# A change to a kernel

A Trainium2 kernel in raw Bass. Each change is traced through the code before it is run; then its result is given, and at the end why.

## The inputs

From the reference program:

~~~python
kernel_name = 'mk_macaron_d1_jaxref_r4_0318c1'
_drawn_inputs = setup_inputs
def setup_inputs(seed: int=0):
    np.random.seed(seed)
    _w = jnp.asarray
    def _L0_attn_setup():
        import jax, jax.numpy as jnp
        import numpy as np
        NUM_HEADS = 16
        ROPE_BASE = 10000.0
        QK_GAIN_INIT = 12.0
        EPS = 1e-06
        ROPE_MASK = jnp.asarray(np.tile([1.0, 0.0], NUM_HEADS // 2), dtype=jnp.float32)
        def _rope_cos_sin(seqlen, head_dim, dtype):
            half = head_dim // 2
            inv_freq = ROPE_BASE ** (-jnp.arange(0, half, dtype=jnp.float32) / half)
            theta = jnp.arange(seqlen, dtype=jnp.float32)[:, None] * inv_freq[None, :]
            return (jnp.cos(theta).astype(dtype), jnp.sin(theta).astype(dtype))
        def _apply_rope(t, cos, sin):
            d2 = t.shape[-1] // 2
            t1, t2 = (t[..., :d2], t[..., d2:])
            c = cos[None, :, None, :]
            s = sin[None, :, None, :]
            return jnp.concatenate([t1 * c - t2 * s, t1 * s + t2 * c], axis=-1)
        def _unit_norm(t):
            return t * jax.lax.rsqrt(jnp.sum(t * t, axis=-1, keepdims=True) + EPS)
        key = jax.random.key(seed)
        k0, k1, k2 = jax.random.split(key, 3)
        B, S, Dm = (2, 512, 512)
        x = jax.random.normal(k0, (B, S, Dm), dtype=jnp.float32)
        w_qkv = jax.random.normal(k1, (Dm, 3 * Dm), dtype=jnp.float32) * Dm ** (-0.5)
        w_out = jax.random.normal(k2, (Dm, Dm), dtype=jnp.float32) * Dm ** (-0.5)
        q_gain = jnp.full((NUM_HEADS,), QK_GAIN_INIT, dtype=jnp.float32)
        return {'x': x, 'w_qkv': w_qkv, 'w_out': w_out, 'q_gain': q_gain}
    _L0_attn_in = _L0_attn_setup()
    def _L0_ffn_setup():
        import jax, jax.numpy as jnp
        import numpy as np
        DIM_IN = 512
        DIM_HIDDEN = 2048
        key = jax.random.key(seed)
        k_x, k_g, k_u, k_d = jax.random.split(key, 4)
        s_in = 1.0 / np.sqrt(DIM_IN)
        s_hid = 1.0 / np.sqrt(DIM_HIDDEN)
        x = jax.random.normal(k_x, (4, 512, DIM_IN), dtype=jnp.float32)
        w_gate = jax.random.uniform(k_g, (DIM_HIDDEN, DIM_IN), jnp.float32, -s_in, s_in)
        w_up = jax.random.uniform(k_u, (DIM_HIDDEN, DIM_IN), jnp.float32, -s_in, s_in)
        w_down = jax.random.uniform(k_d, (DIM_IN, DIM_HIDDEN), jnp.float32, -s_hid, s_hid)
        return {'x': x, 'w_gate': w_gate, 'w_up': w_up, 'w_down': w_down}
    _L0_ffn_in = _L0_ffn_setup()
    _d = {'L0_attn_x': _L0_attn_in['x'], 'L0_attn_w_qkv': _L0_attn_in['w_qkv'], 'L0_attn_w_out': _L0_attn_in['w_out'], 'L0_attn_q_gain': _L0_attn_in['q_gain'], 'L0_ffn_w_gate': _L0_ffn_in['w_gate'], 'L0_ffn_w_up': _L0_ffn_in['w_up'], 'L0_ffn_w_down': _L0_ffn_in['w_down']}
    _x0 = _d['L0_attn_x']
    _d['L0_attn_x'] = jax.random.normal(jax.random.fold_in(jax.random.key(seed), 1), (8, 512, 512), dtype=_x0.dtype)
    del _x0
    return _d
def setup_inputs(seed=0):
    import zlib
    import numpy as np
    out = dict(_drawn_inputs(seed))
    spreads = {'L0_attn_q_gain': (12.0, 0.2)}
    factors = {}
    for name, (base, spread) in spreads.items():
        noise = np.random.default_rng([zlib.crc32(name.encode()), seed]).standard_normal(out[name].shape)
        drawn = base * np.exp(spread * noise) if base else spread * noise
        out[name] = jnp.asarray(drawn.astype(out[name].dtype))
    for name, factor in factors.items():
        out[name] = (out[name] * factor).astype(out[name].dtype)
    return out
~~~

## The kernel

This version passes the check below. Parts that the changes do not touch are left out, as marked.

~~~python
import concourse.bass as bass
from concourse import mybir
from concourse.alu_op_type import AluOpType as ALU
ACT = mybir.ActivationFunctionType
AX_X = mybir.AxisListType.X
RMAX = bass.bass_isa.ReduceOp.max
F32, F16, BF16, I32 = mybir.dt.float32, mybir.dt.float16, mybir.dt.bfloat16, mybir.dt.int32
P = 128
B, S, D, H = 8, 512, 512, 16
HD = D // H
HID = 2048
KC = D // P
TT = S // P
HC = HID // P
HH = H // 2
TH = S // 2
QKV_UNITS = ((0, 2, 3, 3, 2), (1, 2, 3, 3, 2))
GH = 4
ST = 3 * HD
MR = 2 * GH
VW = 2 * HD + 2
YW = 2 * HD + 1
SW = P * TT * (TT + 1) // 2
LN_EPS, QK_EPS = 1e-5, 1e-6
LEAST = 2.0 ** -60
MASKED = -1e36
EXP_BITS = 0x7F800000
LN2 = 0.6931471805599453
def build(nc, x, w_qkv, w_out, q_gain, w_gate, w_up, w_down, rope, out):
    def sb(name, cols, dt):
        return nc.alloc_sbuf_tensor(name, [P, cols], dt)
    WG = sb("WG", 2 * KC * HID, F16)[:, :].rearrange("p (s k n) -> p s k n", s=2, k=KC)
    WU = sb("WU", 2 * KC * HID, F16)[:, :].rearrange("p (s k n) -> p s k n", s=2, k=KC)
    WD = sb("WD", 2 * HC * D, F16)[:, :].rearrange("p (s k n) -> p s k n", s=2, k=HC)
    WQ = sb("WQ", 2 * KC * 3 * D, F16)[:, :].rearrange("p (s k n) -> p s k n", s=2, k=KC)
    WO = sb("WO", 2 * KC * D, F16)[:, :].rearrange("p (s k n) -> p s k n", s=2, k=KC)
    at, place = 0, {}
# ... lines 38 to 43 left out
    def words(name, first=0, n=None):
        a, size = place[name]
        n = size - first if n is None else n
        assert first + n <= size
        return arena[:, a + first:a + first + n]
    def halves(name, first=0, n=None):
        return words(name, first, n).bitcast(F16)
# ... lines 51 to 53 left out
    XT = [halves(n).rearrange("p (s k n) -> p s k n", s=2, k=KC) for n in ("xt", "xt2")]
    YT = [halves(n, 0, 2 * S).rearrange("p (s k n) -> p s k n", s=2, k=2) for n in ("yt", "xt")]
    QT = halves("qt").rearrange("p (h n) -> p h n", h=HH)
    KT = halves("kt").rearrange("p (h n) -> p h n", h=HH)
    V = halves("v").rearrange("p (t h c) -> p t h c", t=TT, h=HH)
    P32 = words("work", 0, SW)
    PHI = halves("work", SW, SW // 2)
    PLO = halves("work", SW + SW // 2, SW // 2)
# ... lines 62 to 66 left out
    STK = halves("work", 5 * D, HH * ST).rearrange("p (h c) -> p h c", h=2 * HH)
    fH = [words("ffn", TH * i, TH) for i in range(2)]
    HP = [[halves("ffn", 2 * TH + TH * q + TH // 2 * i, TH // 2) for q in range(2)] for i in range(2)]
    RAW = [arena[:, 2048 * (i + 1):2048 * (i + 2)].rearrange("p (i d) -> p i d", i=4) for i in range(4)]
    WD32 = arena[:, 2048:2048 + HC * D]
    assert place["v"][0] >= 2048 + HC * D and at - KC * 3 * D >= place["work"][0]
    RAWQ = arena[:, at - KC * 3 * D:at].rearrange("p (k n) -> p k n", k=KC)
    WDflat, WQflat = WD.rearrange("p s k n -> p (s k n)").bitcast(F32), WQ.rearrange("p s k n -> p (s k n)").bitcast(F32)
    RAWD = [WDflat[:, HID * i:HID * (i + 1)] for i in range(4)]
    RAWO = WQflat[:, 0:KC * D]
# ... lines 77 to 111 left out
    psum = nc.alloc_psum_tensor("psum", [P, 8 * 512], F32)
    def ps(b, a=0, n=512):
        return psum[:, b * 512 + a:b * 512 + a + n]
    def ps16(b):
        return psum[:, b * 512:(b + 1) * 512].bitcast(F16)
    def turn_bank(u, t):
        return 2 if t % 2 and u != 2 else 3
    QSEG = {3: 0, 2: 512, 0: 896, 1: 1024}
    KSEG = {0: 0, 1: 512, 3: 896, 2: 1024}
    QBANKS, KBANKS = ((3,), (2, 0), (1,)), ((0,), (1, 3), (2,))
    PCOLS = (slice(0, 512), slice(512, SW))
# ... lines 123 to 129 left out
    s = {n: nc.alloc_semaphore(n) for n in names.split()}
    def per(eng, it, ahead):
        def wait(name, n, k, batch=0):
            eng.wait_ge(s[name], it * n + (ahead + batch) * n + k)
        return wait
    def per_step(wait, fill):
        place_of = {fi: j for j, fi in enumerate(stream(fill))}
        def step(name, f, i, back=0):
            j = place_of[f, i] - back
            if fill is not False:
                wait(name, 2 * STEPS, j + 1 - STEPS)
            elif j >= 0:
                wait(name, 2 * STEPS, j + 1)
        return step
    STEPS = 2 * HC
    AHEAD = 2
    def stream(fill):
        first = [(0, i) for i in range(STEPS)] if fill is not None else []
        second = [(1, i) for i in range(STEPS)] if fill is not False else []
        return second[:AHEAD] + first + second[AHEAD:]
    def ffn_units(steps, j):
# ... lines 151 to 154 left out
        if 1 <= j <= n:
            units[0] = units[0] + [("gated",) + steps[j - 1]]
            units[1] = units[1] + [("parts",) + steps[j - 1]]
        if down and down[0][2] % HC == HC - 1:
            units[2] = units[2] + [("residual", down[0][1], down[0][2] // HC)]
        if j >= n:
            units = [sum(units, [])]
        return [u for u in units if u]
    def order(fill):
# ... lines 164 to 171 left out
        def point():
            o.extend(sum(units.pop(0), []))
        if fill:
            (g0, u0), (a0, g1, u1), (d0, g2, u2) = (units.pop(0) for _ in range(3))
            o += [("norm", 3, 2), ("stats", 0, 0)] + g0 + [("turn", 3, 2), ("norm", 3, 3), ("stats", 0, 1), ("split", 3, 2)]
            o += u0 + [("turn", 3, 3), ("norm", 0, 0), ("split", 3, 3)] + a0 + g1
            o += [("turn", 0, 0), ("norm", 0, 1), ("split", 0, 0)] + u1
            o += [("turn", 0, 1)] + d0 + [("split", 0, 1)] + g2 + u2
        else:
            o += [("stats", 0, 0), ("stats", 0, 1), ("norm", 0, 0), ("turn", 0, 0), ("norm", 0, 1), ("split", 0, 0),
                  ("turn", 0, 1), ("split", 0, 1)]
            point()
        late = {0: [("stats", 0, 2)], 1: [("norm", 0, 2), ("turn", 0, 2), ("stats", 0, 3)],
                2: [("split", 0, 2), ("norm", 0, 3), ("turn", 0, 3)], 3: [("split", 0, 3)],
                HC + 2: [("stats", 1, 0)], HC + 3: [("norm", 1, 0), ("turn", 1, 0), ("stats", 1, 1)], HC + 4: [("split", 1, 0)],
                HC + 5: [("norm", 1, 1), ("turn", 1, 1)], HC + 6: [("split", 1, 1)]}
        if not fill:
            late.update({4: [("magnitude", 0, 0)], 5: [("magnitude", 0, 1)], 6: [("magnitude", 0, 2)],
                         7: [("magnitude", 0, 3)], 8: [("magnitude", 1, 0)], 10: [("scales", 0, 0)], 12: [("weights", 1, 0)],
                         14: [("weights", 0, 0)], 15: [("weights", 0, 1)], 16: [("weights", 0, 2)], 17: [("weights", 0, 3)]})
        for i in range(STEPS + 2):
            if i:
                point()
            o += late.get(i, [])
        pieces = sum(units, [])
        def some(n=1):
            for _ in range(n):
                if len(pieces) > 1:
                    o.extend(pieces.pop(0))
        some(2)
        o += [("stats", 1, 2), ("stats", 1, 3)]
        some(1)
        for hf in range(2):
            turns = []
            for t in range(TT + 1):
                if t < TT:
                    o.append(("qkv", hf, t))
                o += turns
                turns = []
                if t < TT and not fill:
                    o.append(("qkv out", hf, t))
                if t:
                    o.append(("unit", hf, t - 1))
                if hf == 0 and t == 0:
                    o += [("norm", 1, 2), ("turn", 1, 2), ("norm", 1, 3), ("split", 1, 2)]
                if t < TT and fill:
                    o.append(("qkv out", hf, t))
                elif t == TT:
                    some(2)
                if t == 0:
                    o += [("y turn", 0, 1)] if hf else []
                    some()
                    o += [] if hf else [("turn", 1, 3), ("split", 1, 3)]
                if t:
                    o.append(("stack", hf, t - 1))
                some(QKV_UNITS[hf][t])
                if t:
                    turns = [("stack turn", hf, t - 1), ("stack out", hf, t - 1)]
                if fill or t == TT:
                    o += turns
                    turns = []
            some()
            for h in range(GH):
                o += [("scores max", hf, h), ("row max", hf, h)]
                if h == GH - 1:
                    o.append(("maxima", hf, 0))
                some()
            o.append(("max rows", hf, 0))
            some()
            for h in range(HH):
                o.append(("scores", hf, h))
                if h:
                    o += [("values", hf, h - 1), ("y out", hf, h - 1)]
                o.append(("exp", hf, h))
                some()
                if h == GH + 1:
                    o.append(("y turn", hf, 0))
                if h < GH:
                    some()
                    o += [("scores max", hf, GH + h), ("row max", hf, GH + h)]
# ... lines 252 to 269 left out
        return o
    def run(stages, fill):
        for name, a, b in order(fill):
            if name in stages:
                stages[name](a, b)
    with nc.Block() as block:
        @block.sync
        def _(sp):
            def half_of(batch, th):
                return batch[th * TH:(th + 1) * TH, :].rearrange("(t p) d -> p t d", p=P)
# ... lines 280 to 303 left out
            for th in range(2):
                sp.wait_ge(s[f"stored{th}"], 16 * B)
        @block.gpsimd
        def _(pool):
            n = [0]
            def link(ins):
                n[0] += 1
                ins.then_inc(s["pool_pro"], 1)
                pool.wait_ge(s["pool_pro"], n[0])
            for m in (ident, ident16, identb, maskq, maskk):
                link(nc.gpsimd.memset(m[:, :], 0.0))
            link(nc.gpsimd.memset(mhalf[:, :], -0.5))
            link(nc.gpsimd.memset(mst[:, :], 0.0))
            link(nc.gpsimd.memset(halves("v"), 1.0))
            for m in (ident, ident16, identb):
                link(nc.gpsimd.affine_select(out=m[:, :], in_=m[:, :], compare_op=ALU.not_equal, fill=1.0,
                                             base=0, pattern=[[-1, P]], channel_multiplier=1))
            link(nc.gpsimd.affine_select(out=maskq[:, :], in_=maskq[:, :], compare_op=ALU.is_ge, fill=MASKED,
                                         base=0, pattern=[[-1, P]], channel_multiplier=1))
            nc.gpsimd.affine_select(out=maskk[:, :], in_=maskk[:, :], compare_op=ALU.is_ge, fill=MASKED,
                                    base=0, pattern=[[1, P]], channel_multiplier=-1).then_inc(s["c_made"], 1)
            pool.wait_ge(s["gmax_in"], 1)
            nc.gpsimd.partition_all_reduce(gall[:, 0:1], gmax[:, 0:1], P, RMAX).then_inc(s["gmax_all"], 1)
            pool.wait_ge(s["wd_lo"], 4)
            kr = KT[ST:ST + MR, :, :]
            link(nc.gpsimd.memset(kr, 4096.0))
            krv = KT[ST:ST + MR, :, :].rearrange("p (a g) n -> p a g n", g=GH)
            link(nc.gpsimd.affine_select(out=krv, in_=krv, compare_op=ALU.is_ge, fill=0.0, base=0,
                                         pattern=[[0, 2], [-2, GH], [0, S]], channel_multiplier=1))
            nc.gpsimd.affine_select(out=krv, in_=krv, compare_op=ALU.is_ge, fill=0.0, base=1,
                                    pattern=[[0, 2], [2, GH], [0, S]], channel_multiplier=-1).then_inc(s["sel_done"], 1)
            pool.wait_ge(s["sel_done"], 1)
            def batch(it, ahead, fill):
                wait = per(pool, it, ahead)
                turns = [0]
                def stats(u, t):
                    wait("var_ready", 12, 4 * u + t + 1)
                    nc.gpsimd.tensor_tensor(rstd[:, t:t + 1], var2[:, t:t + 1], mhalf[:, 0:1], ALU.pow).then_inc(s["rstd_ready"], 1)
                def qkv_out(hf, t):
                    i, c = hf * TT + t, slice(16 * (t % 2), 16 * (t % 2) + 16)
                    wait("ssq_ready", 8, i + 1)
                    nc.gpsimd.tensor_tensor(rn[:, c], ss2[:, c], mhalf[:, :], ALU.pow).then_inc(s["r_ready"], 1)
                def rotate(hf, t):
                    i = hf * TT + t
                    wait("qn_done", 8, i + 1)
                    ev = qn[t % 2].rearrange("p (e o c) -> p e o c", o=2, c=HD)[:, :, 0, :]
                    U = ropeU.rearrange("p (e c) -> p e c", c=HD)
                    W = ropeV.rearrange("p (e c) -> p e c", c=HD)
                    hw = HD // 2
                    def table(a, w):
                        return ropev[:, t, a:a + w].unsqueeze(1).broadcast_to([P, HH, w])
                    nc.gpsimd.tensor_tensor(U, ev, table(0, HD), ALU.mult)
                    nc.gpsimd.tensor_tensor(W[:, :, 0:hw], ev[:, :, hw:HD], table(HD, hw), ALU.mult)
                    turns[0] += 1
                    nc.gpsimd.tensor_tensor(W[:, :, hw:HD], ev[:, :, 0:hw], table(HD + hw, hw), ALU.mult).then_inc(s["pool_chain"], 1)
                    wait("pool_chain", 8, turns[0])
                    nc.gpsimd.tensor_tensor(ev, U, W, ALU.add).then_inc(s["rope_done"], 1)
                def scales(*_):
                    pool.wait_ge(s["gmax_in"], 3)
                    nc.gpsimd.partition_all_reduce(gall[:, 1:3], gmax[:, 1:3], P, RMAX).then_inc(s["gmax_all"], 1)
                run({"stats": stats, "qkv out": qkv_out, "unit": rotate, "scales": scales}, fill)
            batch(0, 0, False)
            with pool.Fori(0, B - 1) as it:
                batch(it, 1, True)
        @block.scalar
        def _(act):
            def scale_rows(j):
                act.wait_ge(s["wsent"], j + 1)
                for i in range(4):
                    c, r = 4 * j + i, RAW[j % 4][:, i, :]
                    ins = nc.scalar.activation(r, r, ACT.Copy, scale=wscale[:, c:c + 1])
                ins.then_inc(s["wscaled"], 1)
            scale_rows(0)
            for j in range(8):
                if j + 1 < 8:
                    scale_rows(j + 1)
                act.wait_ge(s["w_tr"], j + 1)
                W = WG if j < 4 else WU
                for k in range(KC):
                    nc.scalar.activation(W[:, 0, k, (j % 4) * 512:(j % 4 + 1) * 512], ps((j % 2) * 4 + k), ACT.Copy).then_inc(s["w_hi"], 1)
            act.wait_ge(s["scales"], 1)
            for q in range(4):
                nc.scalar.activation(WD[:, 0, 4 * q:4 * q + 4, :], WD32[:, 2048 * q:2048 * (q + 1)].rearrange("p (k n) -> p k n", n=D),
                                     ACT.Copy, scale=gscale[:, 0:1]).then_inc(s["wd_hi"], 1)
            def batch(it, ahead, fill):
                wait = per(act, it, ahead)
                step = per_step(wait, fill)
                def split(u, t):
                    if u < 3:
                        wait("xt_ps", 12, 4 * u + t + 1)
                    else:
                        wait("xt_ps", 12, 8 + t + 1, -1)
                    nc.scalar.activation(XT[u // 2][:, 0, :, t * P:(t + 1) * P], ps(turn_bank(u, t)).rearrange("p (k n) -> p k n", k=KC), ACT.Copy).then_inc(s["xt_hi"], 1)
                def qkv_out(hf, t):
                    i, b2 = hf * TT + t, t % 2
                    wait("qk_ps", 8, i + 1)
                    if t >= 2:
                        wait("st_lo", 8, i - 1)
                    nc.scalar.activation(qn[b2], ps(0), ACT.Square, scale=unscale[:, 1:2]).then_inc(s["sq_done"], 1)
                    nc.scalar.activation(qs[b2], ps(0), ACT.Copy, scale=unscale[:, 1:2]).then_inc(s["qs_done"], 1)
                    wait("v_ps", 8, i + 1)
                    nc.scalar.activation(V[:, t, :, HD:2 * HD], ps(1, 0, 256).rearrange("p (h c) -> p h c", c=HD),
                                         ACT.Copy, scale=2.0 ** -17).then_inc(s["vhi_done"], 1)
                def stack(hf, t):
                    i = hf * TT + t
                    wait("rope_done", 8, i + 1)
                    if t:
                        wait("kt_ps", 8, i)
                    q3 = qn[t % 2].rearrange("p (h c) -> p h c", c=HD)
                    nc.scalar.activation(STK[:, :, 0:HD], q3, ACT.Copy)
                    nc.scalar.activation(STK[:, 0:HH, HD:2 * HD], q3[:, 0:HH, :], ACT.Copy)
                    nc.scalar.activation(STK[:, HH:2 * HH, 2 * HD:ST], q3[:, HH:2 * HH, :], ACT.Copy).then_inc(s["st_hi"], 1)
                def stack_out(hf, t):
                    wait("qt_ps", 8, hf * TT + t + 1)
                    nc.scalar.activation(QT[0:ST, :, t * P:(t + 1) * P], ps16(2)[0:ST, :].rearrange("p (h n) -> p h n", h=HH),
                                         ACT.Copy).then_inc(s["qt_ev"], 1)
                def max_rows(hf, g):
                    wait("mt_ps", 4, hf * 2 + g + 1)
                    nc.scalar.activation(QT[ST:ST + MR, g * GH, :], ps16(3)[ST:ST + MR, 0:S], ACT.Copy).then_inc(s["mt_copied"], 1)
                def exp(hf, h):
                    k = hf * HH + h
                    for m, c in enumerate(PCOLS):
                        wait("s2_ps", 32, 2 * k + m + 1)
                        if k:
                            wait("plo_done", 32, 2 * k - 1 + m)
                        nc.scalar.activation(P32[:, c], ps(0, 0, SW)[:, c], ACT.Exp, bias=lnbias[:, 0:1], scale=hscale[:, k:k + 1])
                    if k:
                        wait("pv_ps", 16, k)
                    for c in PCOLS:
                        nc.scalar.activation(PHI[:, c], ps(0, 0, SW)[:, c], ACT.Exp, bias=lnbias[:, 0:1],
                                             scale=hscale[:, k:k + 1]).then_inc(s["phi_done"], 1)
                def y_turn(hf, g):
                    k = hf * 2 + g
                    wait("yt_ps", 4, k + 1)
                    nc.scalar.activation(YT[hf][:, 0, g, :], ps(3), ACT.Copy).then_inc(s["yt_hi"], 1)
                def gated(f, i):
                    step("gu_ps", f, i)
                    step("h_lo", f, i, 2)
                    nc.scalar.activation(fH[i % 2], ps(4 + i % 2, 0, TH), ACT.Tanh, scale=tscale[:, i % HC:i % HC + 1]).then_inc(s["tanh_done"], 1)
                def parts(f, i):
                    step("gated", f, i)
                    step("down_done", f, i, 2)
                    nc.scalar.activation(HP[i % 2][0], fH[i % 2], ACT.Copy).then_inc(s["h_hi"], 1)
                def weights(out_, k):
                    if out_:
                        act.wait_ge(s["scales"], 2)
                        nc.scalar.activation(WO[:, 0], RAWO.rearrange("p (k n) -> p k n", k=KC), ACT.Copy, scale=gscale[:, 2:3]).then_inc(s["pro_hi"], 1)
                    else:
                        act.wait_ge(s["pro_lo"], 1)
                        nc.scalar.activation(WQ[:, 0, k], RAWQ[:, k], ACT.Copy, scale=gscale[:, 1:2]).then_inc(s["pro_hi"], 1)
# ... lines 454 to 461 left out
        def _(dve):
            V_ = nc.vector
            n = [0]
            def link(ins):
                n[0] += 1
                ins.then_inc(s["dve_pro"], 1)
                dve.wait_ge(s["dve_pro"], n[0])
            def power_of_two(out, in_):
                link(V_.tensor_scalar(out, in_, LEAST, None, ALU.max))
                link(V_.tensor_scalar(out.bitcast(I32), out.bitcast(I32), EXP_BITS, None, ALU.bitwise_and))
# ... lines 472 to 479 left out
            def w_scales(j):
                c = slice(4 * j, 4 * j + 4)
                dve.wait_ge(s[f"raw{j % 4}"], 16 * (j // 4 + 1))
                link(V_.tensor_reduce(wmax[:, c], RAW[j % 4], AX_X, ALU.max, apply_absolute_value=True))
                power_of_two(wpow[:, c], wmax[:, c])
                link(V_.reciprocal(wrec[:, c], wpow[:, c]))
                V_.tensor_scalar(wscale[:, c], wrec[:, c], 2.0 ** 13, None, ALU.mult).then_inc(s["wsent"], 1)
            w_scales(0)
            w_scales(1)
            for j in range(8):
                if j + 2 < 8:
                    w_scales(j + 2)
                W = WG if j < 4 else WU
# ... lines 493 to 506 left out
            V_.tensor_reduce(gmax[:, 0:1], WD32, AX_X, ALU.max, apply_absolute_value=True).then_inc(s["gmax_in"], 1)
            dve.wait_ge(s["gmax_all"], 1)
            power_of_two(gpow[:, 0:1], gall[:, 0:1])
            link(V_.reciprocal(grec[:, 0:1], gpow[:, 0:1]))
            link(V_.tensor_scalar(unscale[:, 0:1], gpow[:, 0:1], 2.0 ** -14, None, ALU.mult))
            V_.tensor_scalar(gscale[:, 0:1], grec[:, 0:1], 2.0 ** 13, None, ALU.mult).then_inc(s["scales"], 1)
            dve.wait_ge(s["scales"], 1)
            for q in range(4):
                dve.wait_ge(s["wd_hi"], q + 1)
                V_.scalar_tensor_tensor(out=WD[:, 1, 4 * q:4 * q + 4, :].rearrange("p k n -> p (k n)"), in0=WD32[:, 2048 * q:2048 * (q + 1)], scalar=gscale[:, 0:1],
                                        in1=WD[:, 0, 4 * q:4 * q + 4, :].rearrange("p k n -> p (k n)"), op0=ALU.mult, op1=ALU.subtract).then_inc(s["wd_lo"], 1)
            pro_link = link
            LINKS = 3 * TT * 2 + 2 * TT * 2 + 4 + H * 2
            def batch(it, ahead, fill):
                wait = per(dve, it, ahead)
                step = per_step(wait, fill)
                n = [0]
                def link(ins):
                    n[0] += 1
                    ins.then_inc(s["dve_chain"], 1)
                    wait("dve_chain", LINKS, n[0])
                def stats(u, t):
                    src = (xa, xa, xb)[u]
                    if u == 0:
                        wait(f"x_in{t // 2}", 16, 16)
                    else:
                        wait(f"x{u}_done", TT, t + 1)
                    n[0] += 1
                    V_.bn_stats(stat[:, 6 * t:6 * t + 6], src[:, t, :]).then_inc(s["dve_chain"], 1)
                    wait("dve_chain", LINKS, n[0])
                    V_.memset(carrier[:, 4 * u + t:4 * u + t + 1], 0.0)
                    link(V_.bn_aggr(mv[:, 2 * t:2 * t + 2], stat[:, 6 * t:6 * t + 6]))
                    V_.tensor_scalar(var2[:, t:t + 1], mv[:, 2 * t + 1:2 * t + 2], LN_EPS, 2.0 ** -18, ALU.add, ALU.mult).then_inc(s["var_ready"], 1)
                def norm(u, t):
                    src = (xa, xa, xb, xb)[u]
                    k, batch = (4 * u + t, 0) if u < 3 else (8 + t, -1)
                    wait("rstd_ready", 12, k + 1, batch)
                    if k >= 2 or fill is not False:
                        wait("xt_ps", 12, k - 1, batch)
                    if t % 2 and u == 2:
                        wait("s2_ps", 32, 32)
                    V_.tensor_scalar(xn[t % 2], src[:, t, :], mv[:, 2 * t:2 * t + 1], rstd[:, t:t + 1], ALU.subtract, ALU.mult).then_inc(s["xn_done"], 1)
                def split(u, t):
                    if u < 3:
                        wait("xt_hi", 12, 4 * u + t + 1)
                    else:
                        wait("xt_hi", 12, 8 + t + 1, -1)
                    c = slice(t * P, (t + 1) * P)
                    V_.tensor_tensor(XT[u // 2][:, 1, :, c], ps(turn_bank(u, t)).rearrange("p (k n) -> p k n", k=KC), XT[u // 2][:, 0, :, c], ALU.subtract).then_inc(s["xt_lo"], 1)
                def gated(f, i):
                    g, u = ps(4 + i % 2, 0, TH), ps(4 + i % 2, TH, TH)
                    step("tanh_done", f, i)
                    V_.scalar_tensor_tensor(out=fH[i % 2], in0=fH[i % 2], scalar=1.0, in1=g, op0=ALU.add, op1=ALU.mult).then_inc(s["a_done"], 1)
                    step("a_done", f, i)
                    V_.scalar_tensor_tensor(out=fH[i % 2], in0=fH[i % 2], scalar=2.0 ** -50, in1=u, op0=ALU.mult, op1=ALU.mult).then_inc(s["gated"], 1)
                def parts(f, i):
                    step("h_hi", f, i)
                    V_.tensor_tensor(HP[i % 2][1], fH[i % 2], HP[i % 2][0], ALU.subtract).then_inc(s["h_lo"], 1)
                def residual(f, th):
                    step("down_done", f, HC * (th + 1) - 1)
                    dst, name = ((xa, "x1_done"), (xb, "out_ready"))[f]
                    for t in (2 * th, 2 * th + 1):
                        V_.scalar_tensor_tensor(out=dst[:, t, :], in0=ps(6 * f + t % 2), scalar=unscale[:, 0:1], in1=dst[:, t, :],
                                                op0=ALU.mult, op1=ALU.add).then_inc(s[name], 1)
                def qkv_out(hf, t):
                    i, c = hf * TT + t, slice(16 * (t % 2), 16 * (t % 2) + 16)
                    wait("sq_done", 8, i + 1)
                    link(V_.tensor_reduce(ss[:, c], qn[t % 2].rearrange("p (h c) -> p h c", c=HD), AX_X, ALU.add))
                    V_.tensor_scalar(ss2[:, c], ss[:, c], QK_EPS, 2.0 ** -24, ALU.add, ALU.mult).then_inc(s["ssq_ready"], 1)
                    wait("vhi_done", 8, i + 1)
                    V_.scalar_tensor_tensor(out=V[:, t, :, 0:HD], in0=ps(1, 0, 256).rearrange("p (h c) -> p h c", c=HD), scalar=2.0 ** -17,
                                            in1=V[:, t, :, HD:2 * HD], op0=ALU.mult, op1=ALU.subtract).then_inc(s["vlo_done"], 1)
                def unit(hf, t):
                    i, b2 = hf * TT + t, t % 2
                    wait("r_ready", 8, i + 1)
                    wait("qs_done", 8, i + 1)
                    link(V_.tensor_tensor(rn[:, 16 * b2:16 * b2 + HH], rn[:, 16 * b2:16 * b2 + HH], gain[:, 4 * H + hf * HH:4 * H + (hf + 1) * HH], ALU.mult))
                    V_.tensor_tensor(qn[b2].rearrange("p (h c) -> p h c", c=HD), qs[b2].rearrange("p (h c) -> p h c", c=HD),
                                     rn[:, 16 * b2:16 * b2 + 16].unsqueeze(2).broadcast_to([P, 2 * HH, HD]), ALU.mult).then_inc(s["qn_done"], 1)
                def stack(hf, t):
                    wait("st_hi", 8, hf * TT + t + 1)
                    q3 = qn[t % 2].rearrange("p (h c) -> p h c", c=HD)
                    V_.tensor_tensor(STK[:, 0:HH, 2 * HD:ST], q3[:, 0:HH, :], STK[:, 0:HH, 0:HD], ALU.subtract)
                    V_.tensor_tensor(STK[:, HH:2 * HH, HD:2 * HD], q3[:, HH:2 * HH, :], STK[:, HH:2 * HH, 0:HD], ALU.subtract).then_inc(s["st_lo"], 1)
                def stack_out(hf, t):
                    wait("kt_ps", 8, hf * TT + t + 1)
                    V_.tensor_copy(KT[0:ST, :, t * P:(t + 1) * P], ps16(3)[0:ST, :].rearrange("p (h n) -> p h n", h=HH)).then_inc(s["kt_ev"], 1)
                mnegv = mneg[:, :].rearrange("p (t h) -> p t h", t=TT)
                mstv = mst[:, :].rearrange("p (t h c) -> p t h c", t=TT, c=2)
                def row_max(hf, h):
                    for bank, tiles in enumerate(QBANKS):
                        wait("s1_ps", 48, 3 * (hf * HH + h) + bank + 1)
                        for t in tiles:
                            ins = V_.tensor_reduce(mnegv[:, t, h:h + 1], ps(0, QSEG[t], (t + 1) * P), AX_X, ALU.max, negate=True)
                        ins.then_inc(s["smax_done"], 1)
                def maxima(hf, g):
                    k = hf * 2 + g
                    wait("smax_done", 48, 3 * (hf * HH + (g + 1) * GH))
                    if k:
                        wait("mt_ps", 4, k)
                    src = mnegv[:, :, g * GH:(g + 1) * GH]
                    link(V_.tensor_scalar(mstv[:, :, :, 0], src, 2.0 ** -12, None, ALU.mult))
                    V_.scalar_tensor_tensor(out=mstv[:, :, :, 1], in0=src, scalar=2.0 ** -12, in1=mstv[:, :, :, 0], op0=ALU.mult, op1=ALU.subtract).then_inc(s["mst_done"], 1)
                def max_rows(hf, g):
                    wait("mt_copied", 4, hf * 2 + g + 1)
                    V_.tensor_copy(QT[ST:ST + MR, g * GH + 1:(g + 1) * GH, :],
                                   QT[ST:ST + MR, g * GH, :].unsqueeze(1).broadcast_to([MR, GH - 1, S])).then_inc(s["mrow_done"], 1)
                def exp(hf, h):
                    for m, c in enumerate(PCOLS):
                        wait("phi_done", 32, 2 * (hf * HH + h) + m + 1)
                        V_.tensor_tensor(PLO[:, c], P32[:, c], PHI[:, c], ALU.subtract).then_inc(s["plo_done"], 1)
                def y_out(hf, h):
                    wait("pv_ps", 16, hf * HH + h + 1)
                    if h % GH == 0 and hf:
                        wait("yt_ps", 4, h // GH + 1)
                    yv = Yf[h // GH][:, :, h % GH, :]
                    yp = ps(3, 0, TT * YW).rearrange("p (t c) -> p t c", t=TT)
# ... lines 624 to 630 left out
                def y_turn(hf, g):
                    wait("yt_hi", 4, hf * 2 + g + 1)
                    V_.tensor_tensor(YT[hf][:, 1, g, :], ps(3), YT[hf][:, 0, g, :], ALU.subtract).then_inc(s["yt_lo"], 1)
                def out_residual(_, t):
                    wait("op_ps", TT, t + 1)
                    if t % 2 == 0 and fill:
                        wait(f"stored{t // 2}", 16, 16, -1)
                    V_.scalar_tensor_tensor(out=xb[:, t, :], in0=ps(t % 3), scalar=unscale[:, 2:3], in1=xa[:, t, :], op0=ALU.mult, op1=ALU.add).then_inc(s["x2_done"], 1)
                def magnitude(out_, k):
                    dve.wait_ge(s["out_in" if out_ else "qkv_in"], 16)
                    if out_:
                        pro_link(V_.tensor_reduce(gmax[:, 2:3], RAWO, AX_X, ALU.max, apply_absolute_value=True))
                    else:
                        pro_link(V_.tensor_reduce(qmax[:, k:k + 1], RAWQ[:, k], AX_X, ALU.max, apply_absolute_value=True))
                def scales(*_):
                    V_.tensor_reduce(gmax[:, 1:2], qmax[:, :], AX_X, ALU.max).then_inc(s["gmax_in"], 2)
                    dve.wait_ge(s["gmax_all"], 2)
                    power_of_two(gpow[:, 1:3], gall[:, 1:3])
                    pro_link(V_.reciprocal(grec[:, 1:3], gpow[:, 1:3]))
                    pro_link(V_.tensor_scalar(unscale[:, 1:2], gpow[:, 1:2], 2.0 ** -22, None, ALU.mult))
                    pro_link(V_.scalar_tensor_tensor(out=unscale[:, 2:3], in0=gpow[:, 1:2], scalar=2.0 ** -18, in1=gpow[:, 2:3], op0=ALU.mult, op1=ALU.mult))
                    V_.tensor_scalar(gscale[:, 1:3], grec[:, 1:3], 2.0 ** 13, None, ALU.mult).then_inc(s["scales"], 1)
                    dve.wait_ge(s["scales"], 2)
                def weights(out_, k):
                    dve.wait_ge(s["pro_hi"], 1 if out_ else k + 2)
                    W, raw, c = ((WO, RAWO, 2) if out_ else (WQ[:, :, k:k + 1], RAWQ[:, k], 1))
                    V_.scalar_tensor_tensor(out=W[:, 1].rearrange("p k n -> p (k n)"), in0=raw, scalar=gscale[:, c:c + 1],
                                            in1=W[:, 0].rearrange("p k n -> p (k n)"), op0=ALU.mult, op1=ALU.subtract).then_inc(s["pro_lo"], 1)
# ... lines 659 to 668 left out
        def _(pe):
            T_ = nc.tensor
            def three(o, lhs, rhs, first, last):
                T_.matmul(o, lhs(0), rhs(0), start=first, stop=False)
                T_.matmul(o, lhs(0), rhs(1), start=False, stop=False)
                return T_.matmul(o, lhs(1), rhs(0), start=False, stop=last)
            pe.wait_ge(s["c_made"], 1)
            for j in range(8):
                pe.wait_ge(s["wscaled"], j + 1)
                if j >= 2:
                    pe.wait_ge(s["w_lo"], 4 * (j - 1))
                for k in range(KC):
                    for i in range(4):
                        ins = T_.transpose(ps((j % 2) * 4 + k, i * P, P), RAW[j % 4][:, i, k * P:(k + 1) * P], ident[:, :])
                ins.then_inc(s["w_tr"], 1)
            pe.wait_ge(s["down_in"], 64)
            pe.wait_ge(s["w_lo"], 32)
            for m in range(16):
                q, t = m // 4, m % 4
                if m >= 8:
                    pe.wait_ge(s["dn_st"], m - 7)
                for i in range(4):
                    ins = T_.transpose(ps(m % 8, i * P, P), RAWD[t][:, (4 * q + i) * P:(4 * q + i + 1) * P], ident[:, :])
                ins.then_inc(s["dn_tr"], 1)
            pe.wait_ge(s["wd_lo"], 4)
            pe.wait_ge(s["sel_done"], 1)
            def batch(it, ahead, fill):
                wait = per(pe, it, ahead)
                step = per_step(wait, fill)
                bank3 = [("xt_lo", 12, 10, -1) if fill is not False else None]
                bank2 = [None]
                scored = [None]
                def take(last, *reader):
                    if last[0]:
                        wait(*last[0])
                    last[0] = reader
                def turn(u, t):
                    k, batch = (4 * u + t, 0) if u < 3 else (8 + t, -1)
                    wait("xn_done", 12, k + 1, batch)
                    take(bank3 if turn_bank(u, t) == 3 else bank2, "xt_lo", 12, k + 1, batch)
                    for kc in range(KC):
                        ins = T_.transpose(ps(turn_bank(u, t), kc * P, P), xn[t % 2][:, kc * P:(kc + 1) * P], ident[:, :])
                    ins.then_inc(s["xt_ps"], 1)
                def half_product(f, i, W, at):
                    th, c = i // HC, i % HC
                    for kc in range(KC):
                        ins = three(ps(4 + i % 2, at, TH), lambda q: W[:, q, kc, c * P:(c + 1) * P],
                                    lambda q: XT[f][:, q, kc, th * TH:(th + 1) * TH], kc == 0, kc == KC - 1)
                    return ins
                def gate(f, i):
                    step("gated", f, i, 2)
                    if i % HC == 0:
                        wait("xt_lo", 12, 8 * f + 2 * (i // HC + 1), -f)
                    half_product(f, i, WG, 0)
                def up(f, i):
                    half_product(f, i, WU, TH).then_inc(s["gu_ps"], 1)
                def down(f, i):
                    th, c = i // HC, i % HC
                    step("h_lo", f, i)
                    if c == 0 and th:
                        wait(("x1_done", "out_ready")[f], TT, 2, -f)
                    elif c == 0 and f == 0 and fill:
                        wait("x2_done", TT, TT, -1)
                    for t in range(2):
                        ins = three(ps(6 * f + t), lambda q: HP[i % 2][q][:, t * P:(t + 1) * P], lambda q: WD[:, q, c, :], c == 0, c == HC - 1)
                    ins.then_inc(s["down_done"], 1)
                def qkv(hf, t):
                    i = hf * TT + t
                    if hf == 0:
                        wait("xt_lo", 12, 4 + t + 1)
                    if t:
                        wait("qs_done", 8, i)
                        wait("vlo_done", 8, i)
                    elif hf:
                        wait("phi_done", 32, 2 * HH)
                    else:
                        wait("x1_done", TT, TT)
                    if fill is False and i == 0:
                        wait("pro_lo", 0, 1 + KC)
                    for kc in range(KC):
                        ins = three(ps(0).rearrange("p (a n) -> p a n", a=2), lambda q: XT[0][:, q, kc, t * P:(t + 1) * P],
                                    lambda q: WQ[:, q, kc, 0:2 * D].rearrange("p (a n) -> p a n", a=2)[:, :, hf * 256:(hf + 1) * 256], kc == 0, kc == KC - 1)
                    ins.then_inc(s["qk_ps"], 1)
                    for kc in range(KC):
                        ins = three(ps(1, 0, 256), lambda q: XT[0][:, q, kc, t * P:(t + 1) * P],
                                    lambda q: WQ[:, q, kc, 2 * D + hf * 256:2 * D + (hf + 1) * 256], kc == 0, kc == KC - 1)
                    ins.then_inc(s["v_ps"], 1)
                def stack_turn(hf, t):
                    i = hf * TT + t
                    wait("st_lo", 8, i + 1)
                    if i == 0:
                        wait(*bank2[0])
                    elif t:
                        wait("qt_ev", 8, i)
                    for h in range(HH):
                        ins = T_.transpose(ps16(2)[0:ST, h * P:(h + 1) * P], STK[:, h, :], ident16[:, :])
                    ins.then_inc(s["qt_ps"], 1)
                    take(bank3, "kt_ev", 8, i + 1)
                    for h in range(HH):
                        ins = T_.transpose(ps16(3)[0:ST, h * P:(h + 1) * P], STK[:, HH + h, :], ident16[:, :])
                    ins.then_inc(s["kt_ps"], 1)
                def bank_free(bank):
                    if scored[0]:
                        name, k = scored[0]
                        if name == "smax_done":
                            wait(name, 48, 3 * k + bank + 1)
                        else:
                            wait(name, 32, 2 * k + min(bank, 1) + 1)
                def scores_max(hf, h):
# ... lines 778 to 790 left out
                def max_rows(hf, g):
                    wait("mst_done", 4, hf * 2 + g + 1)
                    take(bank3, "mt_copied", 4, hf * 2 + g + 1)
                    for t in range(TT):
                        ins = T_.transpose(ps16(3)[ST:ST + MR, t * P:(t + 1) * P], mst[:, t * MR:(t + 1) * MR], ident16[:, :])
                    ins.then_inc(s["mt_ps"], 1)
                def scores(hf, h):
                    k = hf * HH + h
                    if h % GH == 0:
                        wait("mt_copied", 4, k // GH + 1)
                    elif h % GH == 1:
                        wait("mrow_done", 4, k // GH + 1)
                    for bank, tiles in enumerate(KBANKS):
                        bank_free(bank)
# ... lines 805 to 811 left out
                def values(hf, h):
                    k = hf * HH + h
                    wait("plo_done", 32, 2 * (k + 1))
                    take(bank3, "y_read", 16, k + 1)
                    for t in range(TT):
                        for kt in range(t + 1):
                            c = KSEG[kt] + (t - kt) * P
                            T_.matmul(ps(3, t * YW, YW), PHI[:, c:c + P], V[:, kt, h, 0:YW], start=kt == 0, stop=False)
                            ins = T_.matmul(ps(3, t * YW + HD, HD + 1), PLO[:, c:c + P], V[:, kt, h, HD:YW], start=False, stop=kt == t)
                    ins.then_inc(s["pv_ps"], 1)
                def y_turn(hf, g):
                    k = hf * 2 + g
                    wait("ynorm_done", 16, GH * (k + 1))
                    take(bank3, "yt_lo", 4, k + 1)
                    for t in range(TT):
                        ins = T_.transpose(ps(3, t * P, P), Yf[g][:, t].rearrange("p h c -> p (h c)"), ident[:, :])
                    ins.then_inc(s["yt_ps"], 1)
                def out_chunks(t, chunks):
                    for kc in chunks:
                        ins = three(ps(t % 3), lambda q: YT[kc // 2][:, q, kc % 2, t * P:(t + 1) * P], lambda q: WO[:, q, kc, :], kc == 0, kc == KC - 1)
                    return ins
                def out_part(_, t):
                    if t == 3:
                        wait("x2_done", TT, 1)
                    elif t == 0:
                        wait("yt_lo", 4, 3)
                        wait("phi_done", 32, 32)
                    out_chunks(t, range(KC - 1))
                def out_product(_, t):
                    wait("yt_lo", 4, 4)
                    out_chunks(t, [KC - 1]).then_inc(s["op_ps"], 1)
# ... lines 843 to 849 left out
_INS = ["L0_attn_x", "L0_attn_w_qkv", "L0_attn_w_out", "L0_attn_q_gain", "L0_ffn_w_gate", "L0_ffn_w_up", "L0_ffn_w_down"]
def rope_table():
    import numpy as np
    half = HD // 2
    freq = np.float32(10000.0) ** (-np.arange(half, dtype=np.float32) / np.float32(half))
    theta = np.arange(S, dtype=np.float32)[:, None] * freq[None, :]
    c, sn = np.cos(theta), np.sin(theta)
    return np.concatenate([c, c, -sn, sn], axis=1).astype(np.float32)
def kernel(**inputs):
# ... lines 859 to 863 left out
    for name in _INS:
        a = np.ascontiguousarray(inputs[name])
        arrays[f"in_{name}"] = a
        args.append(nc.dram_tensor(f"in_{name}", a.shape, F32, kind="ExternalInput").ap())
    arrays["rope_table"] = rope_table()
    args.append(nc.dram_tensor("rope_table", (S, 64), F32, kind="ExternalInput").ap())
    args.append(nc.dram_tensor("out", (B, S, D), F32, kind="ExternalOutput").ap())
# ... lines 871 to 874 left out
~~~

## The check

Each version is built for the chip and then run in the instruction-level simulator with its race detector on. The run must end, and the outputs must be finite and agree with the reference within bounds. A version can fail by a data race, a semaphore race, a deadlock, NaN or inf, wrong values, a read of memory that it has not written, or a refusal by the build. The simulator fills memory that was never written with NaN and refuses most reads of bytes that still belong to an earlier tile.

## Change 1, to the kernel above

~~~diff
--- before.py
+++ after.py
@@ -187,7 +187,7 @@
                 HC + 5: [("norm", 1, 1), ("turn", 1, 1)], HC + 6: [("split", 1, 1)]}
         if not fill:
             late.update({4: [("magnitude", 0, 0)], 5: [("magnitude", 0, 1)], 6: [("magnitude", 0, 2)],
-                         7: [("magnitude", 0, 3)], 8: [("magnitude", 1, 0)], 10: [("scales", 0, 0)], 12: [("weights", 1, 0)],
+                         7: [("magnitude", 0, 3)], 8: [("magnitude", 1, 0)], 10: [("scales", 0, 0)], 11: [("pickers", 0, 0)], 12: [("weights", 1, 0)],
                          14: [("weights", 0, 0)], 15: [("weights", 0, 1)], 16: [("weights", 0, 2)], 17: [("weights", 0, 3)]})
         for i in range(STEPS + 2):
             if i:
@@ -208,15 +208,13 @@
                     o.append(("qkv", hf, t))
                 o += turns
                 turns = []
-                if t < TT and not fill:
-                    o.append(("qkv out", hf, t))
                 if t:
                     o.append(("unit", hf, t - 1))
                 if hf == 0 and t == 0:
                     o += [("norm", 1, 2), ("turn", 1, 2), ("norm", 1, 3), ("split", 1, 2)]
-                if t < TT and fill:
+                if t < TT:
                     o.append(("qkv out", hf, t))
-                elif t == TT:
+                else:
                     some(2)
                 if t == 0:
                     o += [("y turn", 0, 1)] if hf else []
@@ -324,15 +322,6 @@
                                     base=0, pattern=[[1, P]], channel_multiplier=-1).then_inc(s["c_made"], 1)
             pool.wait_ge(s["gmax_in"], 1)
             nc.gpsimd.partition_all_reduce(gall[:, 0:1], gmax[:, 0:1], P, RMAX).then_inc(s["gmax_all"], 1)
-            pool.wait_ge(s["wd_lo"], 4)
-            kr = KT[ST:ST + MR, :, :]
-            link(nc.gpsimd.memset(kr, 4096.0))
-            krv = KT[ST:ST + MR, :, :].rearrange("p (a g) n -> p a g n", g=GH)
-            link(nc.gpsimd.affine_select(out=krv, in_=krv, compare_op=ALU.is_ge, fill=0.0, base=0,
-                                         pattern=[[0, 2], [-2, GH], [0, S]], channel_multiplier=1))
-            nc.gpsimd.affine_select(out=krv, in_=krv, compare_op=ALU.is_ge, fill=0.0, base=1,
-                                    pattern=[[0, 2], [2, GH], [0, S]], channel_multiplier=-1).then_inc(s["sel_done"], 1)
-            pool.wait_ge(s["sel_done"], 1)
             def batch(it, ahead, fill):
                 wait = per(pool, it, ahead)
                 turns = [0]
@@ -361,7 +350,16 @@
                 def scales(*_):
                     pool.wait_ge(s["gmax_in"], 3)
                     nc.gpsimd.partition_all_reduce(gall[:, 1:3], gmax[:, 1:3], P, RMAX).then_inc(s["gmax_all"], 1)
-                run({"stats": stats, "qkv out": qkv_out, "unit": rotate, "scales": scales}, fill)
+                def pickers(*_):
+                    pool.wait_ge(s["wd_lo"], 4)
+                    kr = KT[ST:ST + MR, :, :]
+                    krv = kr.rearrange("p (a g) n -> p a g n", g=GH)
+                    link(nc.gpsimd.memset(kr, 4096.0))
+                    link(nc.gpsimd.affine_select(out=krv, in_=krv, compare_op=ALU.is_ge, fill=0.0, base=0,
+                                                 pattern=[[0, 2], [-2, GH], [0, S]], channel_multiplier=1))
+                    nc.gpsimd.affine_select(out=krv, in_=krv, compare_op=ALU.is_ge, fill=0.0, base=1,
+                                            pattern=[[0, 2], [2, GH], [0, S]], channel_multiplier=-1).then_inc(s["sel_done"], 1)
+                run({"stats": stats, "qkv out": qkv_out, "unit": rotate, "scales": scales, "pickers": pickers}, fill)
             batch(0, 0, False)
             with pool.Fori(0, B - 1) as it:
                 batch(it, 1, True)
@@ -691,7 +689,6 @@
                     ins = T_.transpose(ps(m % 8, i * P, P), RAWD[t][:, (4 * q + i) * P:(4 * q + i + 1) * P], ident[:, :])
                 ins.then_inc(s["dn_tr"], 1)
             pe.wait_ge(s["wd_lo"], 4)
-            pe.wait_ge(s["sel_done"], 1)
             def batch(it, ahead, fill):
                 wait = per(pe, it, ahead)
                 step = per_step(wait, fill)
@@ -745,6 +742,7 @@
                         wait("x1_done", TT, TT)
                     if fill is False and i == 0:
                         wait("pro_lo", 0, 1 + KC)
+                        wait("sel_done", 0, 1)
                     for kc in range(KC):
                         ins = three(ps(0).rearrange("p (a n) -> p a n", a=2), lambda q: XT[0][:, q, kc, t * P:(t + 1) * P],
                                     lambda q: WQ[:, q, kc, 0:2 * D].rearrange("p (a n) -> p a n", a=2)[:, :, hf * 256:(hf + 1) * 256], kc == 0, kc == KC - 1)
~~~

### Trace

1. The hunks.
- Hunk 1: adds `("pickers", 0, 0)` at `late[11]`, only when `not fill`.
- Hunk 2: in the first batch, `("qkv out", hf, t)` moves from before `("unit", hf, t - 1)` to after it, and behind the norm/turn/split group at hf=0, t=0. Touches `qn`, `qs`, `rn`, `V`, banks 0, 1, 3 and their semaphores.
- Hunk 3: removes the prologue block that writes `KT[96:104]` (ST=96, MR=8), with `pool.wait_ge(s["wd_lo"], 4)`, two `link` waits and `pool.wait_ge(s["sel_done"], 1)`.
- Hunk 4: adds `pickers` to the Pool stages: same three instructions, no closing wait on `sel_done`.
- Hunk 5: removes PE's prologue wait on `sel_done`.
- Hunk 6: adds `wait("sel_done", 0, 1)` in `qkv` at i=0 of the first batch.

2. How often does `pickers` run? `late.update` sits under `if not fill`. Pool calls `batch(0, 0, False)` once and the loop with `True`; only Pool's dictionary holds the name, so `run` skips it on other engines. Key 11 is new and lies within `range(34)`. One increment of `sel_done`.

3. Does `link` in `pickers` count correctly? Pool's `batch` defines `turns`, not `n` or `link`, so the outer `link` is used. The prologue makes 5+1+1+1+3+1 = 12 links; `pickers` makes numbers 13 and 14 on `pool_pro`, each waited at once. The memset and both `affine_select` are chained by these waits. Shapes and operands are unchanged: SBUF, f16, partitions 96 to 103.

4. Value of the new PE wait: `it * 0 + (0 + 0) * 0 + 1` = 1, met by the single increment. Can it deadlock? Pool's first batch before `pickers`: stats (0,0..3), then `scales` at key 10, waiting `gmax_in` ≥ 3, given by DVE's `scales` (1 + 2). None of it needs PE's `qkv`, which comes after all 34 points. `wd_lo` = 4 comes from DVE's prologue. No cycle.

5. Who reads `KT[96:104]`? The score matmuls, whose lines are left out. In `order` they follow `("qkv", 0, 0)`, which now carries the wait on PE; matmuls issued after that wait see the finished rows. Later batches run behind it on the same queue.

6. Is the later write to the `kt` bytes safe against aliases? The arena placement is left out. Printed aliases: `RAW` and `WD32` cover words 2048 to 10240; the assert puts `v` at or above 10240 and `RAWQ` inside or above `work`. `WD32`'s last readers are DVE's `wd_lo` instructions, each behind `wd_hi`, and `pickers` keeps the wait for `wd_lo` ≥ 4. `XT`, `fH`, `HP` have their own names. DVE's `stack_out` writes `KT[0:ST]`, partitions 0 to 95, disjoint from 96 to 103.

7. Removed `pool.wait_ge(s["wd_lo"], 4)` ahead of Pool's batch: Pool's first instruction is now stats (0,0), waiting `var_ready` ≥ 1. DVE increments that after its four waits and `wd_lo` instructions, and `rstd`, `var2` are not shown as arena aliases. Pool's `rotate` comes after `pickers`, which still waits. Nothing lost.

8. Removed `pool.wait_ge(s["sel_done"], 1)`: the Pool neighbour after the last `affine_select` is stats (1,0), waiting on `var_ready` ≥ 5 and touching `rstd`, `var2`, `mhalf`. The Trainium skill, "GPSIMD Engine Reference", warns that consecutive Pool instructions are no barrier between cores; this matters only for shared bytes, and no later Pool instruction touches `KT`.

9. Removed PE wait: did `sel_done` order anything besides `KT`? It implied completion of Pool's prologue. The constants are covered by `c_made`, incremented after the linked memsets of `mst` and `v`. `gall[:, 0:1]` reaches DVE through `gmax_all`. PE keeps `wd_lo` ≥ 4 for `WD`.

10. Hunk 2, branch logic. Old: `elif t == TT: some(2)`; new: `else`, reached only at t=4. Same count of `some` calls; the `fill` order is unchanged. First-batch sequence, hf=0:
- t=0: qkv0, norm(1,2), turn(1,2), norm(1,3), split(1,2), qkvout0, turn(1,3), split(1,3).
- t=1: qkv1, unit0, qkvout1, stack0; turns deferred.
- t=2: qkv2, stack turn0, stack out0, unit1, qkvout2, stack1.
- t=4: turns 2, unit3, stack3, turns 3.

11. Deadlock at t=0? ACT: split(1,2) waits `xt_ps` ≥ 7, from PE turn(1,2), behind qkv0, waiting `xn_done` ≥ 7 from DVE norm(1,2). That waits `rstd_ready` ≥ 7 and `xt_ps` ≥ 5, both earlier. norm(1,3) waits `xt_ps` ≥ 6, earlier. qkv0 needs `xt_lo` ≥ 5, `x1_done` ≥ 4, `pro_lo` ≥ 5, none behind qkvout0. All producers precede their consumers in the list.

12. Deadlock at t=1, 2? DVE unit0 waits `r_ready` ≥ 1 and `qs_done` ≥ 1 from qkvout0, earlier. Pool rotate0 waits `qn_done` ≥ 1, then Pool qkvout1 waits `ssq_ready` ≥ 2; ACT qkvout1 waits only `qk_ps` ≥ 2 and `v_ps` ≥ 2. PE qkv2 waits `qs_done` ≥ 2, `vlo_done` ≥ 2 from qkvout1, earlier. ACT qkvout2 waits `st_lo` ≥ 1 from stack0, earlier. Last trip: i=7 waits `st_lo` ≥ 6, from stack(1,1), i=5, listed at t=2. Free of cycles.

13. Data hazards from the swap. ACT's relative order of qkvout, stack and stack out is unchanged, since ACT has no printed `unit`. `qn[0]` rewritten at t=2 is behind `st_lo` ≥ 1, which follows unit0, rotate0 and stack0. `rn[:, 0:16]` rewritten by Pool at t=2 waits `ssq_ready` ≥ 3, which follows `sq_done` ≥ 3 and thus `st_lo` ≥ 1, after unit0's read; Pool's own rotate0 also waited `qn_done` ≥ 1. unit(t-1) and qkvout(t) use opposite halves `t % 2`.

14. PSUM banks at t=0: split(1,2) uses `turn_bank(1,2)` = 3, qkvout0 uses banks 0 and 1. On bank 1 DVE reads after `vhi_done`; PE rewrites banks 0 and 1 after `qs_done` and `vlo_done`. These waits are by count and unaffected.

15. Semaphore counts: each semaphore has one incrementing engine and its increments keep their order in t. `dve_chain` links are numbered as emitted; their number per batch is unchanged, so `LINKS` holds.

16. Lines left out (the rest of `order`, `ffn_units`, the stage tables, `scores`, `scores_max`, arena layout) are not judged.

17. Weighing. No printed line gives a certain fault: every wait has a producer earlier in the list, and the swapped stages touch disjoint halves. The riskiest new access is the late Pool write of `KT[96:104]` against the score matmuls, closed by `wait("sel_done", 0, 1)` in `qkv`, and against `WD32`, closed by `pool.wait_ge(s["wd_lo"], 4)`. The remaining risk is an alias in the unseen arena layout, which would show as a data race. The forecast is a pass.

Verdict before the run: it passes the check (chance of passing: 85 in 100).

### Result

The version failed with a data race.

~~~text
RaceCondition: Serialization hazard (Pool instruction with Q7 core 6 writing SBUF partitions 96-111 then Pool instruction with Q7 core 0 writing SBUF partitions 96-111): the earlier instruction is Pool instruction #27 and engine Pool is only synchronized with Pool instructions through #25 when the current instruction issues; two Q7 cores both reading, or both writing, the same 16 SBUF partitions at the same time can corrupt data and hang the Pool engine (seen on trn2 hardware). Make the Pool engine wait for the earlier instruction's completion before it issues the current one.
Earlier instruction:
I-167 :  PL PartitionAllReduce wait:S[gmax_in]>=3 out=[dt.float32@gall_set+1:[[3, 128], [1, 2]]] in=[dt.float32@gmax_set+1:[[3, 128], [1, 2]]] isa_opcode=240 verify=True op_name=PartitionAllReduce _channels=128 _reduce_op=ReduceOp.max  update:S[gmax_all]++1
Current instruction:
I-169 :  PL Memset wait:S[wd_lo]>=4 out=[dt.float16@arena_set+3708672:[[38472, 8], [1, 4096]]] mode=Const constant=27648  update:S[pool_pro]++1
~~~

## Trying a fix

The message names two Pool writes: the earlier, #27, is the `PartitionAllReduce` of `scales`, with core 6 on partitions 96-111; the current one is the `Memset` of `pickers`, whose output starts at partition 96, so core 0 serves it. Pool is synchronized only through #25. Hunk 4's move puts this memset after the second all-reduce, and its only wait, `wd_lo` >= 4, comes from DVE's prologue and says nothing of that all-reduce. A repair must wait for its completion: `gmax_all` reaches 2 exactly then. The wait belongs in `pickers`, where the core mapping changes. The same slip stands at the other end: hunk 4 drops the closing wait on `sel_done`, so core 0 can still run the last `affine_select` when `stats` (1,0) puts core 6 there; `var_ready` does not cover it.

~~~diff
--- before.py
+++ after.py
@@ -353,4 +353,5 @@
                 def pickers(*_):
                     pool.wait_ge(s["wd_lo"], 4)
+                    pool.wait_ge(s["gmax_all"], 2)
                     kr = KT[ST:ST + MR, :, :]
                     krv = kr.rearrange("p (a g) n -> p a g n", g=GH)
@@ -360,4 +361,5 @@
                     nc.gpsimd.affine_select(out=krv, in_=krv, compare_op=ALU.is_ge, fill=0.0, base=1,
                                             pattern=[[0, 2], [2, GH], [0, S]], channel_multiplier=-1).then_inc(s["sel_done"], 1)
+                    pool.wait_ge(s["sel_done"], 1)
                 run({"stats": stats, "qkv out": qkv_out, "unit": rotate, "scales": scales, "pickers": pickers}, fill)
             batch(0, 0, False)
~~~

Both edges of `pickers` now wait for completion. `gmax_all` gets one increment in the prologue and one in `scales`, both issued before the wait for 2; `sel_done` gets its one increment just before its wait, so neither can deadlock. The earlier `stats` instructions are complete through DVE's `norm` waits before `gmax_in` reaches 3. No count changes. What remains is an alias of `kt` in the left-out layout or a fault of the moved `qkv out` that the first message hid. Chance of passing: 87 in 100.

The patched version passed the check.

The pass confirms that the patched version meets the check; it was not run on a chip. Its first wait cures the reported hazard by real ordering. The closing wait on `sel_done` was not tested alone, so its need rests on the code. The patch keeps the late `pickers` and the moved `qkv out`, and gives up only the overlap of Pool's neighbouring stages with the block. No other printed place needs mending.

## Why change 1 failed

The rule comes from the message: two Q7 cores must not both write, or both read, one 16-partition group at once, whatever the bytes. It reports corruption and hangs on trn2. In the passing kernel `wd_lo` ≥ 4 implied that the first all-reduce had finished, since DVE passes `dve.wait_ge(s["gmax_all"], 1)` before its `wd_lo` instructions. The wait on `sel_done` closed the block.

The trace in hindsight. No step compared the Q7 cores of the moved memset with those of the instruction in front of it. Step 3 says "The memset and both `affine_select` are chained by these waits", which covers only the three among themselves. Step 4 names `scales` at key 10 just before `pickers`, but tests it for deadlock alone. Steps 6 and 17 took the kept `wd_lo` wait as protecting only `WD32`; its guarantee does not extend to the second all-reduce.

Step 8 is false against the message: "this matters only for shared bytes". `gall` and `KT` share no bytes. On that assumption the step dismissed the removed `sel_done` wait, which the patched version restores. The removed block, fenced on both sides while touching only `KT[ST:ST + MR]`, was the printed hint. Step 17 is false as well: it says "No printed line gives a certain fault" and puts the remaining risk in "an alias in the unseen arena layout", but both instructions that the message names are printed, in Pool's `scales` and `pickers`, and no alias is involved. The counts in steps 3, 11 and 12 hold.

To carry over. When a Pool compute instruction is moved, compare the start partitions of its operands with those of the Pool instructions that can be in flight with it, before and after. Where two of them put different Q7 cores on the same 16 partitions, and both read or both write there, the later one must issue behind a wait that implies the earlier one's completion or an explicit drain, even where no bytes are shared. A wait carried along with the block may have implied that order only at its old place.
